# A change to a kernel

A Trainium2 kernel in raw Bass. Each change is traced through the code before it is run; then its result is given, and at the end why.

## The kernel

This version passes the check below. Parts that the changes do not touch are left out, as marked.

~~~python
import concourse.bass as bass
from concourse import mybir
from contextlib import ExitStack
fp32 = mybir.dt.float32
bf16 = mybir.dt.bfloat16
fp32r = mybir.dt.float32r
i32 = mybir.dt.int32
ALU = mybir.AluOpType
ACT = mybir.ActivationFunctionType
AX = mybir.AxisListType.X
P = 128
F = 128
H = 4
FH = F // H
U = 4
ROW0 = F + H
KW = F + 2 * H
KB = 3
VW = ROW0 + 1
GW = 160
BT = 6
# ... lines 22 to 39 left out
def gnn_kernel(nc, ins, out):
    N = ins["x"].shape[0]
    E = ins["src"].shape[0]
    NB = -(-N // P)
    LASTR = N - (NB - 1) * P
    NN = NB * P
# ... lines 46 to 51 left out
    JN = NB + 1
    NT = NB * JN
# ... lines 54 to 56 left out
    NBATCH = -(-NT // BT)
    BANKS = -(-NB // 4)
    BP = 4 * BANKS
    KGROUPS = -(-NB // KB)
# ... lines 61 to 67 left out
    REST = SETS - SB
# ... lines 69 to 71 left out
    HBANK = (BANKS + 1) // 2
    HNB = 4 * HBANK
    QBANK = HBANK // 2
    QNB = 4 * QBANK
    PIECES = [(0, QNB), (QNB, HNB), (HNB, NB)]
    ACT1 = range(0, HNB - 4)
    ACT2 = range(NB - (NB - HNB) // 2, NB)
    assert QNB and QNB <= ACT1[-1] and HNB < ACT2[0]
    def blocks(i):
        return range(4 * i, min(4 * i + 4, NB))
    def nodes(i):
        return slice(blocks(i)[0], blocks(i)[-1] + 1)
    def piece_of(i):
        return 0 if i < QBANK else 1 if i < HBANK else 2
# ... lines 86 to 102 left out
    def batch(k):
        return range(BT * k, min(BT * k + BT, NT))
# ... lines 105 to 118 left out
    with ctx:
        def sb(name, shape, dt=fp32):
            return ctx.enter_context(nc.sbuf_tensor(name, shape, dt))
        def sem(name):
            return ctx.enter_context(nc.semaphore(name))
# ... lines 124 to 137 left out
        X = sb("X", [P, NB, F])
        XT = sb("XT", [P, NN])
# ... lines 140 to 146 left out
        SUMS = big[:, AG_0:AG_0 + NB * VW].rearrange("p (b k) -> p b k", k=VW)
        SPLIT = big[:, AG_0:AG_0 + NB * ROW0]
        NX = big[:, NX_0:NX_0 + NN].rearrange("p (b f) -> p b f", f=F)
# ... lines 150 to 161 left out
        XH = xh_r[:, 0:NN].rearrange("p (b f) -> p b f", f=F)
        XL = xl_r[:, 0:NN].rearrange("p (b f) -> p b f", f=F)
# ... lines 164 to 185 left out
        CT = NREL * 4
        ohs = ring[:, 0:3 * (2 * OH1 + CT)].rearrange("p (r n) -> p r n", r=3)
        ohx = ring[:, 3840:3840 + 2 * (2 * OH1 + CT)].rearrange("p (r n) -> p r n", r=2)
        adj = ring[:, 6400:6400 + ABUF * 4 * P].rearrange("p (r n) -> p r n", r=ABUF)
        adjf = adjf_r[:, :].rearrange("p (r n) -> p r n", r=XBUF)
        identr = identr_r[:, :]
# ... lines 192 to 197 left out
        ohd = vo[:, 3 * BT * VW:3 * BT * (VW + P)].rearrange("p (r t k) -> p r t k", r=3, t=BT)
        adj3v = vo[:, 0:3 * ACH * 2 * P].bitcast(bf16).rearrange("p (r k n) -> p r k n", r=3, k=ACH)
        PAY = vo[:, 0:PAYS * JN * CW].bitcast(bf16).rearrange("p (r c k j) -> p r c k j", r=2, k=PAYS, j=JN)
        g_row = vo[:, 0:ROW0]
# ... lines 202 to 210 left out
        g_w = vo[:, 1230:1230 + H]
        g_idx = vo[:, 1242:1243].bitcast(i32)
        g_dix = vo[:, 1244:1245].bitcast(i32)
# ... lines 214 to 219 stand in the diff
        EWS = sb("EWS", [P, NT])
        SD = sb("SD", [P, 2, NCH])
        SI = vo[:, 0:2 * NCH].bitcast(i32).rearrange("p (k c) -> p k c", k=2)
# ... lines 223 to 232 left out
        iotam = sb("iotam", [P, P])
        iotab = sb("iotab", [P, P], bf16)
        pcol = sb("pcol", [P, 1])
        pcolm = sb("pcolm", [P, 1])
        ident = sb("ident", [P, P])
# ... lines 238 to 286 left out
        S = sb("S", [4, U, P])
# ... lines 288 to 301 left out
        wself = sb("wself", [P, NB, H])
# ... lines 303 to 317 left out
        rden = sb("rden", [P, NB, H])
        st = sb("st", [P, NB, 6])
        ma = sb("ma", [P, NB])
        mb = sb("mb", [P, NB])
        mean2 = sb("mean2", [P, NB])
        eps = sb("eps", [P, 1])
        rstd = sb("rstd", [P, NB])
        shift = sb("shift", [P, NB])
# ... lines 326 to 374 left out
        place_done = sem("place_done")
        slots_cp = sem("slots_cp")
# ... lines 377 to 386 left out
        sdp_ready = sem("sdp_ready")
        gen_ready = sem("gen_ready")
# ... lines 389 to 394 stand in the diff
        hots_src = sem("hots_src")
        hots_dst = sem("hots_dst")
        gathered_up = sem("gathered_up")
        scattered = sem("scattered")
        z_step = sem("z_step")
        z_ready = sem("z_ready")
# ... lines 401 to 408 stand in the diff
        rc_out = sem("rc_out")
        norm_act = sem("norm_act")
        norm_dve = sem("norm_dve")
        var_ready = sem("var_ready")
        std_ready = sem("std_ready")
        scale_ready = sem("scale_ready")
        xt_act = sem("xt_act")
        xt_dve = sem("xt_dve")
        xp_top = sem("xp_top")
        xp_rest = sem("xp_rest")
        xp_mid = sem("xp_mid")
        xp_low = sem("xp_low")
        pairs_ready = sem("pairs_ready")
# ... lines 422 to 426 left out
        identr_ready = sem("identr_ready")
# ... lines 428 to 441 left out
        upx = sem("upx")
# ... lines 443 to 461 left out
        g_self = sem("g_self")
# ... lines 463 to 475 left out
        def norm_wait(eng, n, piece=2):
            eng.wait_ge(norm_act, 3 * n - 2 + piece)
            if piece:
                eng.wait_ge(norm_dve, 2 * n - 2 + piece)
# ... lines 480 to 488 left out
        def batch_end(k):
            return min(BT * (k + 1), NT)
# ... lines 491 to 509 left out
        def _(sp):
# ... lines 511 to 618 left out
            for piece, (b0_, b1_) in enumerate(PIECES):
                norm_wait(sp, 5, piece)
                b1_ = min(b1_, NB - 1)
# ... lines 622 to 625 left out
        def _(pool):
            G = nc.gpsimd
            G.iota(iota_i[:, :], pattern=[[1, P]], base=0, channel_multiplier=0).then_inc(iotas, 1)
            G.iota(m16_i[:, :], pattern=[[0, P // 16], [1, 16]], base=0, channel_multiplier=0).then_inc(iotas, 1)
            G.iota(pcol_i[:, :], pattern=[[0, 1]], base=0, channel_multiplier=1).then_inc(iotas, 1)
            G.iota(thr_i[:, :], pattern=[[P, NB]], base=0, channel_multiplier=0).then_inc(iotas, 1)
            pool.wait_ge(consts, 1)
            G.memset(attr[MAIN:P, :], 0.0).then_inc(pool_consts, 1)
            pool.wait_ge(pool_consts, 1)
            G.memset(zeros[:, :], 0.0).then_inc(pool_consts, 1)
            G.memset(onesb[:, :], 1.0).then_inc(pool_consts, 1)
            G.memset(SLc[:, :, :, :], 0.0).then_inc(pool_consts, 1)
            G.memset(attrS[:, :, ATT:ATW], 1.0).then_inc(pool_consts, 1)
            pool.wait_ge(iotas, 4)
            G.tensor_copy(IJ[:, :], iota_i[:, 1:JN + 1]).then_inc(pool_consts, 1)
            G.tensor_copy(IB, iota_i[:, 1:NB + 1].unsqueeze(2).to_broadcast([P, NB, CW])).then_inc(pool_consts, 1)
            pool.wait_ge(base_ready, 1)
            pool.wait_ge(fields_ready, 1)
            for b in range(NB):
                at = pool.value_load(cbi[0:1, b:b + 1], min_val=0, max_val=NCH - CW)
                G.tensor_copy(Wk[:, b, :, :], comb[:, 0:2, bass.ds(at, CW)])
                G.tensor_copy(Wp[:, b, 0, :, :, :], comb[:, 2:5, bass.ds(at, CW)].rearrange("p k c -> p c k").unsqueeze(3).to_broadcast([P, CW, 3, 2])).then_inc(win_cp, 1)
            pool.wait_ge(attr_tr, 4)
            G.tensor_copy(IN, iota_i[:, :].unsqueeze(2).to_broadcast([P, P, CW])).then_inc(pool_consts, 1)
            for h in range(2):
                cs = slice(16 * HALF[h][0], 16 * (HALF[h][-1] + 1))
                pool.wait_ge(ew_act, 3 * h + 2)
                G.tensor_tensor(ewr[:, cs], EW[:, cs], ewp[:, 0, cs], ALU.subtract).then_inc(ew_sub, 1)
                pool.wait_ge(ew_act, 3 * h + 3)
                pool.wait_ge(ew_sub, 2 * h + 1)
                G.tensor_tensor(ewp[:, 2, cs], ewr[:, cs], ewp[:, 1, cs], ALU.subtract).then_inc(ew_sub, 1)
                pool.wait_ge(ew_sub, 2 * h + 2)
                for b in (range(0, EARLY), range(EARLY, NB))[h]:
                    at = pool.value_load(cbi[0:1, b:b + 1], min_val=0, max_val=NCH - CW)
                    G.tensor_copy(Wp[:, b, 1, :, :, :], ewp[:, :, bass.ds(at, CW)].rearrange("p k c -> p c k").unsqueeze(3).to_broadcast([P, CW, 3, 2])).then_inc(win_ew, 1)
            pool.wait_ge(place_done, NB)
            G.memset(vals[:, :, :, ROW0:VW], 1.0).then_inc(ones_col, 1)
            general = general_of(pool)
            def sums_gather(L):
                wide = ROW0 if L == 0 else F
                kind, ago = min(L, 1), max(L - 1, 0) * NCH
                with pool.Fori(0, NCH) as c:
                    pool.wait_ge(g_idxs[kind], c + (ago + 1))
                    pool.sem_inc(passed, 1)
                    G.indirect_dma_start(g_row[:, 0:wide], None, tab[L],
                                         bass.IndirectOffsetOnAxis(ap=g_idx[:, 0:1], axis=0)).then_inc(g_got[kind], 16)
                    if L == 0:
                        G.indirect_dma_start(g_nd, None, ndt,
                                             bass.IndirectOffsetOnAxis(ap=g_dix[:, 0:1], axis=0)).then_inc(g_got[kind], 16)
                    if L == 3:
                        G.indirect_dma_start(g_rel, None, ins["rel_emb"],
                                             bass.IndirectOffsetOnAxis(ap=g_dix[:, 0:1], axis=0)).then_inc(g_got[kind], 16)
            with pool.If(general == 1):
                pool.wait_ge(g_tab, 16)
                with pool.Fori(0, NCH) as c:
                    pool.wait_ge(g_max_i, c + 1)
                    pool.sem_inc(passed, 1)
                    G.indirect_dma_start(g_row, None, tab[0],
# ... lines 684 to 696 stand in the diff
            pool.wait_ge(cnt_ready, 1)
            for i in range(BANKS):
                s = nodes(i)
                n = len(blocks(i))
                pool.wait_ge(gathered_up, NT + NT * (i + 1) // (BANKS + 2))
                G.tensor_tensor(bias3[:, s, :], cnt[:, s].unsqueeze(2).to_broadcast([P, n, F]),
                                bmsg[:, :].unsqueeze(1).to_broadcast([P, n, F]), ALU.mult).then_inc(bias3_step, 1)
                pool.wait_ge(bias3_step, 2 * i + 1)
                G.tensor_tensor(bias3[:, s, :], bias3[:, s, :], bself[:, :].unsqueeze(1).to_broadcast([P, n, F]), ALU.add).then_inc(bias3_step, 1)
# ... lines 706 to 708 left out
            for i in range(BANKS):
                norm_wait(pool, 3, piece_of(i))
                G.tensor_tensor(T1[:, nodes(i), :], T1[:, nodes(i), :],
                                lng[:, :].unsqueeze(1).to_broadcast([P, len(blocks(i)), F]), ALU.mult).then_inc(g_done, 1)
# ... lines 713 to 715 left out
        KEY0 = REST - (-BANKS // 2)
        NSTEP = max(NB + 3, KEY0 + KGROUPS + 2)
        def turn_steps(n):
            return [m for m in (2 * (n - REST), 2 * (n - REST) + 1) if 0 <= m < BANKS]
        def key_steps(n):
            t = n - KEY0
            return [(part, t - part) for part in range(3) if 0 <= t - part < KGROUPS]
        key_at = {}
        for n in range(NSTEP):
# ... lines 725 to 730 stand in the diff
        def pieces_by(b):
            return 2 * SB * (b - 1) // (NB - 2) if b >= 2 else 0
        def row_step(q):
            return min(4 * q + 3, NB - 1) + 2
        def xt_wait(eng, n, i):
            if i < HBANK:
                eng.wait_ge(xt_dve, (n - 1) * HBANK + i + 1)
            else:
                eng.wait_ge(xt_act, (n - 1) * (BANKS - HBANK) + i - HBANK + 1)
        @block.scalar
        def _(act):
# ... lines 742 to 757 left out
            for k in range(2):
                act.wait_ge(edge_tr, k + 1)
                C.copy(SD[:, k, :].rearrange("p (g u) -> p u g", u=U), columns(5 + k)).then_inc(edge_cp, 1)
            act.wait_ge(edge_tr, 3)
            C.copy(TY[:, :].rearrange("p (g u) -> p u g", u=U), columns(7)).then_inc(edge_cp, 1)
            for k in range(4):
                act.wait_ge(attr_tr, 1 + k)
                C.copy(attrE.rearrange("p g (u k) -> p k u g", k=4)[:, k, :, :], columns(k)).then_inc(attr_cols, 1)
            act.wait_ge(attr_cols, 4)
            C.copy(attrS[:, :, 0:16], attrE).then_inc(part_act, 1)
            act.wait_ge(part_dve, 1)
            C.copy(attrS[:, :, 16:32], attrE).then_inc(part_act, 1)
            def heads_copy(k):
                act.wait_ge(w0_tr, k + 1)
                if k == 0:
                    C.copy(W0T[:, :], bank(3)[:, 0:F]).then_inc(w0_cp, 1)
                elif k == 1:
                    C.copy(W0[:, F:KW], bank(3)[:, F:F + 2 * H]).then_inc(w0_cp, 1)
                else:
                    C.copy(WmT[:, :], bank(3)[:, 2 * P:3 * P])
                    C.copy(WsT[:, :], bank(3)[:, 3 * P:4 * P]).then_inc(w0_cp, 1)
            def attr_copy(i):
# ... lines 780 to 782 left out
                C.copy(arT[0:ATK, i % 2, :], bankb(i % 2)[0:ATK, 0:GE]).then_inc(ar_cp, 1)
            def ew_sigmoid(h):
# ... lines 785 to 788 left out
                C.activation(sg, bank(4), ACT.Sigmoid, bias=be2[:, 0:1]).then_inc(sg_ready, 1)
# ... lines 790 to 795 left out
            def ew_parts(h):
                cs = slice(16 * HALF[h][0], 16 * (HALF[h][-1] + 1))
                act.wait_ge(ew_act, 3 * h + 1)
                C.copy(ewp[:, 0, cs], EW[:, cs]).then_inc(ew_act, 1)
                act.wait_ge(ew_sub, 2 * h + 1)
                C.copy(ewp[:, 1, cs], ewr[:, cs]).then_inc(ew_act, 1)
# ... lines 802 to 823 left out
            def slots_copy(b):
                act.wait_ge(place_done, b + 1)
                v = bank(5 + b % 2)[:, 0:3 * JN].rearrange("p (k j) -> p k j", j=JN)
                C.copy(SLr[:, :, b * JN:(b + 1) * JN], v[:, 0:2, :])
                C.copy(SLc[:, :, :, even_spot(b)], v).then_inc(slots_cp, 1)
            def key_part(part, i):
# ... lines 830 to 832 left out
                s = slice(b[0], b[-1] + 1)
                if part == 0:
                    if i == 0:
                        act.wait_ge(ew_mm, SETS)
# ... lines 837 to 842 stand in the diff
                if n < NB:
                    slots_copy(n)
                if n < REST:
                    hidden_piece(2 * (SB + n) + 1)
                for m in turn_steps(n):
                    act.wait_ge(xt_tr, m + 1)
                    C.copy(XT[:, cols(m)], bank(m % 4)[:, 0:width(m)]).then_inc(xt_ready, 1)
# ... lines 850 to 853 left out
                for q in range(BANKS):
                    if n == row_step(q):
                        act.wait_ge(row_tr, q + 1)
                        if q >= 2:
# ... lines 858 to 863 stand in the diff
                each = -(-NB * H // NBATCH)
                for n in range(k * each, min(k * each + each, NB * H)):
                    b, f = n // H, n % H
# ... lines 867 to 873 stand in the diff
                C.copy(SUMS[:, b, :], bank(6 + b % 2)[:, 0:VW]).then_inc(sums_cp, 1)
            for k in range(NBATCH):
                n = len(batch(k))
                act.wait_ge(z_ready, k + 1)
                if k >= 3:
# ... lines 879 to 884 stand in the diff
            for b in range(NB):
                if NBATCH <= ((b + 1) * JN - 1) // BT + 2:
                    sums_copy(b)
            general = general_of(act)
            with act.If(general == 1):
                act.wait_ge(g_nodes, 1)
                C.activation(wself[:, :, :], zz[:, :, :], ACT.Exp).then_inc(g_self, 1)
# ... lines 892 to 907 stand in the diff
                    C.copy(XT[:, cols(i)], PS[:, cols(i)]).then_inc(xt_act, 1)
            def split(n, src, ready):
                for i in range(BANKS + 1):
                    if i < BANKS:
                        ready(i)
                        C.copy(XP[:, nodes(i), 0, :], src[:, nodes(i), :]).then_inc(xp_top, 1)
                    if i:
# ... lines 915 to 924 stand in the diff
                w = even_width(q)
                act.wait_ge(crel_tr, q + 1)
                if q >= 2:
                    act.wait_ge(crel_out[q % 2], 16 * (q // 2))
                C.copy(crel[0:NREL, q % 2, 0:w], bank(7)[0:NREL, 0:w]).then_inc(crel_cp, 1)
            for q in range(BANKS):
                w = even_width(q)
                for b in range(NB):
# ... lines 933 to 935 left out
                        act.wait_ge(applied, s - XBUF + 1)
                    C.copy(adjf[:, s % XBUF, 0:w], bank(s % 3)[:, 0:w]).then_inc(adjf_cp, 1)
# ... lines 938 to 943 stand in the diff
                C.copy(crelT[:, q % 2, 0:w // 2], bank(5 + q % 2)[:, 0:w // 2]).then_inc(crelT_cp, 1)
            rel_rows(BANKS - 1)
            normalise(2, X)
            copy_xt(1)
            for i in range(BANKS):
                act.wait_ge(mm2_add, i + 1)
                C.activation(T1[:, nodes(i), :], NX[:, nodes(i), :], ACT.Silu).then_inc(silu2, 1)
            split(1, T1, lambda i: act.wait_ge(silu2, i + 1))
            with act.If(general == 1):
                act.wait_ge(g_tab, 64)
            for i in range(BANKS):
# ... lines 955 to 968 stand in the diff
                    to, raw = to_widen(act, s)
                    C.copy(to, raw).then_inc(wide_act, 1)
            normalise(5, X)
        @block.vector
        def _(dve):
            done = [0]
            V = nc.vector
            def link(instr):
                done[0] += 1
                instr.then_inc(dve_order, 1)
                dve.wait_ge(dve_order, done[0])
            def loose(instr):
                done[0] += 1
                instr.then_inc(dve_order, 1)
                return done[0]
            def settle():
                dve.wait_ge(dve_order, done[0])
# ... lines 986 to 988 left out
            V.memset(X[:, NB - 1, :], 0.0).then_inc(padded, 1)
# ... lines 990 to 995 left out
            dve.sem_inc(consts, 1)
# ... lines 997 to 1014 left out
            dve.sem_inc(consts, 1)
# ... lines 1016 to 1065 left out
            def heads():
# ... lines 1067 to 1082 left out
                V.scalar_tensor_tensor(b0p[:, :], b0h[:, 0, :], ident[0:3, 0:1], b0p[:, :], ALU.mult, ALU.add).then_inc(heads_ready, 1)
# ... lines 1084 to 1093 left out
            dve.sem_inc(we1_ready, 1)
# ... lines 1095 to 1099 left out
            V.tensor_tensor(attrS[:, :, 32:48], attrE, attrS[:, :, 16:32], ALU.subtract).then_inc(part_dve, 1)
# ... lines 1101 to 1115 left out
            link(V.scalar_tensor_tensor(jr[:, :, :], dg[:, :, :], float(JN), sbm, ALU.mult, ALU.subtract))
            link(V.tensor_tensor(jr[:, :, :], jr[:, :, :], ov[:, :, :], ALU.mult))
            link(V.tensor_tensor(jr2[:, :, :, :].rearrange("p b c t -> p (b c) t"),
                                 jr[:, :, :].rearrange("p b c -> p (b c)").unsqueeze(2).to_broadcast([P, NBC, 2]),
                                 sbm.rearrange("p b c -> p (b c)").unsqueeze(2).to_broadcast([P, NBC, 2]), ALU.add))
            def slot_weights(b):
                dve.wait_ge(slots_cp, b + 1)
                v = bank(5 + b % 2)[:, 3 * JN:6 * JN].rearrange("p (k j) -> p j k", k=3)
                V.tensor_reduce(EWS[:, b * JN:(b + 1) * JN], v, AX, ALU.add).then_inc(ews_done, 1)
            def edge_hots(h, k, turn):
                dve.wait_ge(row_in[k][h % RBUF], 16 * ((turn * NU + h) // RBUF + 1))
                if h >= OBUF:
                    dve.wait_ge(gathered_up, turn * NT + (h - OBUF + 1) * HT)
                raw = rows0 if turn == 0 and h < RBUF else rows
                V.tensor_scalar(ohT[:, k, h % OBUF, :], raw[:, k, h % RBUF, :], pcolm[:, 0:1], None, ALU.is_equal).then_inc(hots_src, 1)
# ... lines 1131 to 1140 stand in the diff
                return [h for h in range(NU) if first_need(h) == k]
            FIRST = [h for h in units_at(0) if HT * h < 2 * BT]
            dve.wait_ge(pool_consts, 8)
            for b in range(NB):
                if b >= 2:
                    dve.wait_ge(place_done, b - 1)
                m = loose(V.tensor_tensor(ohj[:, b % 2, :, :].rearrange("p c (h t) -> p c h t", t=2), IJ2.unsqueeze(1).to_broadcast([P, CW, PJ, 2]),
                                          jr2[:, b, :, :].unsqueeze(2).to_broadcast([P, CW, PJ, 2]), ALU.is_equal))
                loose(V.tensor_tensor(LO[:, b % 2, :, :], IN, lo[:, b, :].unsqueeze(1).to_broadcast([P, P, CW]), ALU.is_equal))
                dve.wait_ge(dve_order, m)
                dve.wait_ge(win_ew, b + 1)
                for half in range(2):
                    o = V.tensor_tensor(PAY[:, b % 2, :, 3 * half:3 * half + 3, :].rearrange("p c k (h t) -> p c k h t", t=2),
                                        ohj[:, b % 2, :, :].rearrange("p c (h t) -> p c h t", t=2).unsqueeze(2).to_broadcast([P, CW, 3, PJ, 2]),
# ... lines 1155 to 1163 left out
            dve.wait_ge(mm0_cp, key_at[0, KGROUPS - 1])
# ... lines 1165 to 1167 left out
            V.tensor_tensor(SDP[:, :, 2, :], sdr[:, :, :], SDP[:, :, 1, :], ALU.subtract).then_inc(sdp_ready, 1)
# ... lines 1169 to 1181 left out
            V.tensor_scalar(exq[:, :], ident[0:4 * H, 0:4 * H], exc[:, 0:1], None, ALU.mult).then_inc(ext_ready, 1)
# ... lines 1183 to 1191 left out
            V.scalar_tensor_tensor(wself[:, :, :], zz[:, :, :], SLOPE, zz[:, :, :], ALU.mult, ALU.max).then_inc(wself_in, 1)
# ... lines 1193 to 1196 left out
            def gathered(k, c0, c1):
                n = len(batch(k))
# ... lines 1199 to 1209 stand in the diff
                dve.wait_ge(gathered_up, batch_end(k))
                zk = z[:, k % 2, 0:n, :].rearrange("p (a i) h -> p a i h", a=a)
                V.tensor_reduce(zk, gathered(k, F, F + 4 * H).rearrange("p a i (t h) -> p a i h t", t=4), AX, ALU.add).then_inc(z_step, 1)
# ... lines 1213 to 1218 left out
                if k + 1 < NBATCH:
                    dst_hots(k + 1, 0)
                dve.wait_ge(w_ready, k + 1)
                va = vals[:, k % 3, 0:n, :].rearrange("p (a i) m -> p a i m", a=a)
# ... lines 1223 to 1230 stand in the diff
                into, wide = (big[:, AG_0:AG_0 + NB * VW], VW) if L == 0 else (AG, P)
                if L:
                    dve.wait_ge(ag_ready, L * BANKS)
# ... lines 1234 to 1242 left out
                with dve.Fori(0, NCH) as c:
# ... lines 1244 to 1253 left out
                    if L == 0:
                        V.tensor_tensor(g_z, g_row[:, F:ROW0], g_nd[:, 0:H], ALU.add).then_inc(g_step[kind], 1)
# ... lines 1256 to 1258 left out
                        V.tensor_tensor(g_lz, g_lz, g_nd[:, H:2 * H], ALU.subtract).then_inc(g_step[kind], 1)
# ... lines 1260 to 1262 left out
                        V.tensor_tensor(g_vals[:, 0:F].rearrange("p (h f) -> p h f", h=H), g_row[:, 0:F].rearrange("p (h f) -> p h f", h=H),
                                        g_vals[:, F:ROW0].unsqueeze(2).to_broadcast([P, H, FH]), ALU.mult).then_inc(g_step[kind], 1)
# ... lines 1265 to 1270 left out
                    with dve.Fori(0, NB) as w:
                        V.tensor_scalar(g_oh, iota[:, :], thr[:, bass.ds(w, 1)], SD[:, 1, bass.ds(c, 1)], ALU.add, ALU.is_equal).then_inc(g_step[kind], 1)
# ... lines 1273 to 1279 left out
            with dve.If(general == 1):
# ... lines 1281 to 1283 left out
                with dve.Fori(0, NCH) as c:
# ... lines 1285 to 1287 left out
                    for h in range(H):
                        V.tensor_scalar(g_dg[:, h, :], ident[:, :], g_row[:, F + h:F + h + 1], None, ALU.mult).then_inc(g_max, 1)
                    with dve.Fori(0, NB) as w:
                        V.tensor_scalar(g_oh, iota[:, :], thr[:, bass.ds(w, 1)], SD[:, 1, bass.ds(c, 1)], ALU.add, ALU.is_equal).then_inc(g_max, 1)
# ... lines 1292 to 1301 left out
                V.tensor_copy(nodeE[:, :, 0:H], sd[:, :, :]).then_inc(g_max, 1)
                dve.wait_ge(g_max, GM + 3)
                V.scalar_tensor_tensor(nodeE[:, :, H:2 * H], mx, SLOPE, mx, ALU.mult, ALU.max).then_inc(g_max, 1)
# ... lines 1305 to 1315 stand in the diff
            norms = [0]
            def pipeline(steps, between):
                marks, due = {}, []
                for t in range(BANKS + len(steps) - 1):
                    for k in reversed(range(len(steps))):
                        i = t - k
                        if 0 <= i < BANKS:
                            if k and marks[i, k - 1]:
                                dve.wait_ge(dve_order, marks[i, k - 1])
                            marks[i, k] = steps[k](i)
                            if k == len(steps) - 1:
                                due += between.get(i, [])
                            if due:
                                due.pop(0)()
            def stats(i):
                for b in blocks(i):
                    m = loose(V.bn_stats(st[:, b, :], NX[:, b, :]))
                return m
            def normalise(dst, *steps):
                norms[0] += 1
                n = norms[0]
                def apply(some):
                    for b in some:
                        o = V.tensor_scalar(dst[:, b, :], NX[:, b, :], rstd[:, b:b + 1], shift[:, b:b + 1], ALU.mult, ALU.add)
                    o.then_inc(norm_dve, 1)
                def variance(h):
                    s = slice(HNB * h, (HNB, NB)[h])
                    settle()
                    loose(V.tensor_tensor(ma[:, s], st[:, s, 1], st[:, s, 4], ALU.subtract))
                    loose(V.tensor_tensor(mean2[:, s], st[:, s, 1], st[:, s, 4], ALU.add))
                    loose(V.tensor_tensor(mb[:, s], st[:, s, 2], st[:, s, 5], ALU.add))
                    settle()
                    link(V.tensor_tensor(ma[:, s], ma[:, s], ma[:, s], ALU.mult))
                    V.scalar_tensor_tensor(mb[:, s], ma[:, s], 0.25 * F, mb[:, s], ALU.mult, ALU.add).then_inc(var_ready, 1)
                def scale(h):
                    s = slice(HNB * h, (HNB, NB)[h])
# ... lines 1352 to 1359 stand in the diff
                dve.wait_ge(scale_ready, 2 * n)
                apply(range(HNB, ACT2[0]))
            def copy_xt(n):
                for i in range(HBANK):
                    dve.wait_ge(xt_tr, BANKS * n + i + 1)
                    V.tensor_copy(XT[:, cols(i)], PS[:, cols(i)]).then_inc(xt_dve, 1)
            def split(n, src):
                def low(i):
                    dve.wait_ge(xp_mid, BANKS * (n - 1) + i + 1)
                    V.tensor_tensor(XP[:, nodes(i), 2, :], AG[:, cols(i)].rearrange("p (b f) -> p b f", f=F), XP[:, nodes(i), 1, :], ALU.subtract).then_inc(xp_low, 1)
                for i in range(BANKS):
                    dve.wait_ge(xp_top, BANKS * n + i + 1)
                    V.tensor_tensor(AG[:, cols(i)].rearrange("p (b f) -> p b f", f=F), src[:, nodes(i), :], XP[:, nodes(i), 0, :], ALU.subtract).then_inc(xp_rest, 1)
# ... lines 1373 to 1392 stand in the diff
                                d[:, 0, :].unsqueeze(1).to_broadcast([P, P, 4]), ALU.is_equal)
                n = len(even(q))
                V.tensor_tensor(buf[:, OH1:OH1 + n * P].rearrange("p (b n t) -> p b n t", b=n, t=2),
                                iotab[:, :].rearrange("p (n t) -> p n t", t=2).unsqueeze(1).to_broadcast([P, n, P // 2, 2]),
# ... lines 1397 to 1419 stand in the diff
            with dve.If(general == 1):
                sums(1)
            def relu_add(i):
                dve.wait_ge(post, i + 1)
                return loose(V.scalar_tensor_tensor(NX[:, nodes(i), :], psum4(i), 0.0, X[:, nodes(i), :], ALU.max, ALU.add))
            normalise(X, relu_add, stats)
            copy_xt(1)
            for i in range(BANKS):
                dve.wait_ge(mm2, i + 1)
                V.tensor_tensor(NX[:, nodes(i), :], psum4(i), bagg[:, :].unsqueeze(1).to_broadcast([P, len(blocks(i)), F]), ALU.add).then_inc(mm2_add, 1)
            split(1, T1)
            for i in range(BANKS):
                dve.wait_ge(silu2, i + 1)
                dve.wait_ge(xr, i + 1)
                V.tensor_tensor(NX[:, nodes(i), :], psum4(i), bu2[:, :].unsqueeze(1).to_broadcast([P, len(blocks(i)), F]), ALU.add).then_inc(xr_add, 1)
            loose(V.tensor_tensor(X[:, :, :], X[:, :, :], lnb[:, :].unsqueeze(1).to_broadcast([P, NB, F]), ALU.add))
            def sums_out2(q):
                dve.wait_ge(scattered, NT + JN * (blocks(q)[-1] + 1))
# ... lines 1438 to 1445 left out
            for k in range(NBATCH):
# ... lines 1447 to 1453 left out
                dve.wait_ge(gathered_up, NT + batch_end(k))
                t = batch(k)
                V.tensor_tensor(vals[:, k % 3, 0:n, 0:F].rearrange("p (a i) f -> p a i f", a=a), gathered(k, 0, F),
                                EWS[:, t[0]:t[-1] + 1].rearrange("p (a i) -> p a i", a=a).unsqueeze(3).to_broadcast([P, a, n // a, F]), ALU.mult).then_inc(vals_ready, 1)
# ... lines 1458 to 1511 left out
        def _(pe):
# ... lines 1513 to 1645 left out
            for n in range(NSTEP):
# ... lines 1647 to 1652 left out
                for m in turn_steps(n):
# ... lines 1654 to 1664 left out
                    if m == 0:
                        pe.wait_ge(w0_in, 16 * W0_LOADS)
                        T.transpose(bank(3)[:, 0:F], W0[:, 0:F], ident[:, :]).then_inc(w0_tr, 1)
# ... lines 1668 to 1671 left out
                    if m == 2:
# ... lines 1673 to 1675 left out
                        T.transpose(bank(3)[:, 3 * P:4 * P], Wsr[:, :], ident[:, :]).then_inc(w0_tr, 1)
# ... lines 1677 to 1688 left out
            def gather0(k):
                if k >= 3:
                    pe.wait_ge(vals_ready, k - 2)
                for i, t in enumerate(batch(k)):
# ... lines 1693 to 1695 left out
                    for part in range(3):
                        T.matmul(PS[:, to:to + ROW0], ohT[:, 0, h % OBUF, l * P:(l + 1) * P], KP[:, source(t), part, :],
                                 start=part == 0, stop=part == 2)
# ... lines 1699 to 1705 stand in the diff
                    if j == 0 and b >= 2:
                        pe.wait_ge(sums_cp, b - 1)
                    T.matmul(bank(6 + b % 2)[:, 0:VW], ohd[:, k % 3, i, :], vals[:, k % 3, i, :],
                             start=j == 0, stop=j == JN - 1).then_inc(scattered, 1)
            def node_extremes():
                pe.wait_ge(ext_ready, 1)
                pe.wait_ge(ew_act, 4)
                T.transpose(bank(4)[0:4 * H, 0:P], ext[:, :], ident[:, :]).then_inc(ext_tr, 1)
# ... lines 1714 to 1754 left out
            T.transpose(bank(7)[0:NB, 0:P], rc[:, :], ident[:, :]).then_inc(rc_tr, 1)
# ... lines 1756 to 1792 left out
            def apply1(s):
# ... lines 1794 to 1804 left out
                if b == NB - 1:
                    if q == 0:
                        pe.wait_ge(identr_ready, 1)
# ... lines 1808 to 1831 left out
            def x_transposed(n):
                for i in range(BANKS):
                    if i in (0, QBANK, HBANK):
                        norm_wait(pe, 2 * n, piece_of(i))
# ... lines 1836 to 1846 left out
            dense(mm2, lambda i: xt_wait(pe, 1, i), [(XT, Wagg[:, :])])
            dense(xr, lambda i: pe.wait_ge(mm2_add, i + 1), [(XT, Wres[:, :])])
            for i in range(BANKS):
                pe.wait_ge(xr_add, i + 1)
                T.matmul(PS[:, cols(i)], Wu1[:, 0, :], XT[:, cols(i)], start=True, stop=True).then_inc(upx, 1)
# ... lines 1852 to 1854 left out
            def gather2(k):
                if k >= 3:
                    pe.wait_ge(vals_ready, NBATCH + k - 2)
                for i, t in enumerate(batch(k)):
                    h, l = t // HT, t % HT
                    pe.wait_ge(hots_src, 2 * NU + h + 1)
                    to = spot(k, i)
                    for part in range(3):
                        o = T.matmul(PS[:, to:to + F], ohT[:, 0, h % OBUF, l * P:(l + 1) * P], XP[:, source(t), part, :],
# ... lines 1864 to 1870 stand in the diff
                    q = b // 4
                    if j == 0 and b % 4 == 0 and q >= 2:
                        pe.wait_ge(ag_ready, 1 * BANKS + q - 1)
                    T.matmul(bank(6 + q % 2)[:, (b % 4) * P:(b % 4 + 1) * P], vals[:, k % 3, i, 0:F], ohd[:, k % 3, i, :],
                             start=j == 0, stop=j == JN - 1).then_inc(scattered, 1)
            gather2(0)
            gather2(1)
            for k in range(NBATCH):
                if k + 2 < NBATCH:
# ... lines 1880 to 1896 left out
            dense(xr, lambda i: xt_wait(pe, 2, i), [(XT, WsT[:, :])])
            pe.wait_ge(xr_add, 2 * BANKS)
            pe.wait_ge(xp_rest, 3 * BANKS)
# ... lines 1900 to 1937 left out
~~~

## The check

Each version is built for the chip and then run in the instruction-level simulator with its race detector on. The run must end, and the outputs must be finite and agree with the reference within bounds. A version can fail by a data race, a semaphore race, a deadlock, NaN or inf, wrong values, a read of memory that it has not written, or a refusal by the build. The simulator fills memory that was never written with NaN and refuses most reads of bytes that still belong to an earlier tile. The race detector takes semaphore waits and drains, with what follows from them, as order. Queue order serves between TensorE's matmuls and transposes, except in the row-tile case below; on another engine it does not order a compute instruction's write after an earlier compute instruction's read, whatever the distance. It also counts as data races, when nothing orders them, two engines on one PSUM bank and 32-partition quadrant, reads included; two matmuls from different row tiles of one tiling mode into one bank and quadrant; and two Pool instructions in which different Q7 cores both read or both write the same 16 partitions, the cores being counted from each operand's start partition. A wait on an engine's compute instruction covers its earlier compute instructions. Most reads of SBUF or PSUM bytes last written under another tensor's name are refused, padding included.

## Change 1, to the kernel above

~~~diff
--- before.py
+++ after.py
@@ -214,6 +214,8 @@
         g_dcl = vo[:, 1246:1247]
         mx = vo[:, 1300:1300 + NB * H].rearrange("p (b h) -> p b h", h=H)
         nodeE = vo[:, 1410:1410 + NB * 2 * H].rearrange("p (b k) -> p b k", k=2 * H)
+        SLr2 = XT[:, 1152:1152 + NT].bitcast(bf16).rearrange("p (t d) -> p t d", d=2)
+        ohb = XT[:, 0:1152].bitcast(bf16).rearrange("p (r t k) -> p r t k", r=3, t=BT)
         SLc = sb("SLc", [P, 3, JN, BP], bf16)
         SLr = sb("SLr", [P, 2, NT], bf16)
         SLd = vo[:, 1700:1700 + JN * BP].bitcast(bf16).rearrange("p (j b t) -> p j b t", j=JN, t=2)
@@ -389,6 +391,7 @@
         wself_in = sem("wself_in")
         wself_ready = sem("wself_ready")
         wk_ready = sem("wk_ready")
+        own_done = sem("own_done")
         ones_col = sem("ones_col")
         dve_order = sem("dve_order")
         row_in = [[sem(f"row_in{k}_{r}") for r in range(RBUF)] for k in range(2)]
@@ -401,8 +404,7 @@
         w_ready = sem("w_ready")
         vals_ready = sem("vals_ready")
         sums_cp = sem("sums_cp")
-        div_done = sem("div_done")
-        x_added = sem("x_added")
+        hots_wide = sem("hots_wide")
         cnt_ready = sem("cnt_ready")
         rc_tr = sem("rc_tr")
         rc_cp = sem("rc_cp")
@@ -684,13 +686,11 @@
                                          bass.IndirectOffsetOnAxis(ap=g_idx[:, 0:1], axis=0)).then_inc(g_max_got, 16)
                 pool.wait_ge(g_tab, 32)
                 sums_gather(0)
-                pool.wait_ge(wk_ready, 1)
+                pool.wait_ge(wk_ready, BANKS)
+                pool.wait_ge(own_done, 1)
                 pool.wait_ge(g_self, 1)
                 G.tensor_tensor(NX.rearrange("p b (h f) -> p b h f", h=H), T0[:, :, 0:F].rearrange("p b (h f) -> p b h f", h=H),
                                 wself[:, :, :].unsqueeze(3).to_broadcast([P, NB, H, FH]), ALU.mult).then_inc(g_self, 1)
-            for i in range(BANKS):
-                pool.wait_ge(div_done, i + 1)
-                G.tensor_tensor(NX[:, nodes(i), :], NX[:, nodes(i), :], X[:, nodes(i), :], ALU.add).then_inc(x_added, 1)
             with pool.If(general == 1):
                 pool.wait_ge(g_tab, 48)
                 sums_gather(1)
@@ -725,6 +725,7 @@
             for step in key_steps(n):
                 key_at[step] = len(key_at) + 1
         KEYS = 3 * KGROUPS
+        TWICE = max(NB - 2, KEY0 + KGROUPS - 1)
         def hid(n):
             r = n % 8
             return kp[:, 2 * r * GE:2 * (r + 1) * GE].bitcast(fp32)
@@ -837,6 +838,16 @@
                     C.copy(T0[:, s, :], v[:, :, 0:ROW0])
                     C.copy(sd[:, s, :], v[:, :, ROW0:KW])
                 C.copy(KP[:, s, part, :], v[:, :, 0:ROW0]).then_inc(mm0_cp, 1)
+            def slots_twice(some):
+                ts = slice(some[0] * JN, (some[-1] + 1) * JN)
+                n = len(some) * JN
+                C.copy(SLr2[:, ts, :], SLr[:, 1, ts].unsqueeze(2).to_broadcast([P, n, 2])).then_inc(pairs_ready, 1)
+            def hots_widened(k, turn):
+                n = len(batch(k))
+                act.wait_ge(hots_dst, turn * NBATCH + k + 1)
+                if k >= 3:
+                    act.wait_ge(scattered, turn * NT + batch_end(k - 3))
+                C.copy(ohd[:, k % 3, 0:n, :], ohb[:, k % 3, 0:n, :]).then_inc(hots_wide, 1)
             for n in range(NSTEP):
                 if n < REST:
                     hidden_piece(2 * (SB + n))
@@ -858,6 +869,11 @@
                             act.wait_ge(row_out[q % 2], 16 * (q // 2))
                         m = len(blocks(q)) * JN
                         C.copy(rowsb[0:m, q % 2, :, :], bankb(7)[0:m, 0:2 * P].rearrange("p (k l) -> p k l", k=2)).then_inc(row_cp, 1)
+                if n == TWICE:
+                    slots_twice(range(0, NB - 1))
+            slots_twice(range(NB - 1, NB))
+            act.wait_ge(place_done, NB)
+            hots_widened(0, 0)
             act.wait_ge(wself_in, 1)
             C.activation(wself[:, :, :], wself[:, :, :], ACT.Exp, bias=negc[:, 0:1]).then_inc(wself_ready, 1)
             def own_values(k):
@@ -867,7 +883,7 @@
                     if n == 0:
                         act.wait_ge(wself_ready, 1)
                     o = C.activation(NX[:, b, f * FH:(f + 1) * FH], T0[:, b, f * FH:(f + 1) * FH], ACT.Copy, scale=wself[:, b, f:f + 1])
-                    if n == NB * H - 1:
+                    if f == H - 1 and (b % 4 == 3 or b == NB - 1):
                         o.then_inc(wk_ready, 1)
             def sums_copy(b):
                 act.wait_ge(scattered, (b + 1) * JN)
@@ -879,6 +895,8 @@
                     act.wait_ge(scattered, batch_end(k - 3))
                 C.activation(vals[:, k % 3, 0:n, F:ROW0], lz[:, k % 2, 0:n, :], ACT.Exp, bias=negc[:, 0:1]).then_inc(w_ready, 1)
                 own_values(k)
+                if k + 1 < NBATCH:
+                    hots_widened(k + 1, 0)
                 for b in range(NB):
                     if k == ((b + 1) * JN - 1) // BT + 2:
                         sums_copy(b)
@@ -892,16 +910,20 @@
                 with act.Fori(0, NCH) as c:
                     act.wait_ge(g_step[0], c * (7 + 2 * NB) + 8)
                     C.activation(g_vals[:, F:ROW0], g_lz, ACT.Exp).then_inc(g_exp, 1)
+            def deviations(n, h):
+                s = slice(*((0, HNB), (HNB, NB))[h])
+                act.wait_ge(var_ready, 2 * n - 1 + h)
+                C.activation(rstd[:, s], mb[:, s], ACT.Sqrt, bias=eps[:, 0:1], scale=1.0 / F).then_inc(std_ready, 1)
+            def scaled_rows(dst, some):
+                for b in some:
+                    o = C.activation(dst[:, b, :], NX[:, b, :], ACT.Identity, bias=shift[:, b:b + 1], scale=rstd[:, b:b + 1])
+                    if b in (QNB - 1, ACT1[-1], ACT2[-1]):
+                        o.then_inc(norm_act, 1)
             def normalise(n, dst):
-                for h, (b0_, b1_) in enumerate(((0, HNB), (HNB, NB))):
-                    act.wait_ge(var_ready, 2 * n - 1 + h)
-                    C.activation(rstd[:, b0_:b1_], mb[:, b0_:b1_], ACT.Sqrt, bias=eps[:, 0:1], scale=1.0 / F).then_inc(std_ready, 1)
+                for h in range(2):
+                    deviations(n, h)
                     act.wait_ge(scale_ready, 2 * n - 1 + h)
-                    for b in (ACT1, ACT2)[h]:
-                        o = C.activation(dst[:, b, :], NX[:, b, :], ACT.Identity, bias=shift[:, b:b + 1], scale=rstd[:, b:b + 1])
-                        if b == QNB - 1:
-                            o.then_inc(norm_act, 1)
-                    o.then_inc(norm_act, 1)
+                    scaled_rows(dst, (ACT1, ACT2)[h])
             def copy_xt(n):
                 for i in range(HBANK, BANKS):
                     act.wait_ge(xt_tr, BANKS * n + i + 1)
@@ -915,10 +937,17 @@
                         act.wait_ge(xp_rest, BANKS * n + i)
                         C.copy(XP[:, nodes(i - 1), 1, :], AG[:, cols(i - 1)].rearrange("p (b f) -> p b f", f=F)).then_inc(xp_mid, 1)
             C.copy(SLd, SLc[:, 1, :, :].unsqueeze(3).to_broadcast([P, JN, BP, 2])).then_inc(pairs_ready, 1)
-            normalise(1, X)
-            for i in range(BANKS):
-                norm_wait(act, 1, piece_of(i))
+            def round_rows(n, i):
+                norm_wait(act, n, piece_of(i))
                 C.copy(XH[:, nodes(i), :], X[:, nodes(i), :]).then_inc(xp_top, 1)
+            for h in range(2):
+                deviations(1, h)
+            act.wait_ge(scale_ready, 1)
+            for i in range(HBANK - 1):
+                scaled_rows(X, blocks(i))
+                round_rows(1, i)
+            act.wait_ge(scale_ready, 2)
+            scaled_rows(X, ACT2)
             act.wait_ge(rc_tr, 1)
             C.copy(crow[:, :], bank(7)[0:NB, 0:P]).then_inc(rc_cp, 1)
             def rel_rows(q):
@@ -938,6 +967,8 @@
                     if s >= ABUF:
                         act.wait_ge(adj_out[s % ABUF], 16 * (s // ABUF))
                     C.copy(adj[:, s % ABUF, 0:w], bank(s % 3)[:, 0:w]).then_inc(adj_cp, 1)
+                    if q == 0 and b % 2 == 0 and HBANK - 1 + b // 2 < BANKS:
+                        round_rows(1, HBANK - 1 + b // 2)
                     if q and b == 4:
                         rel_rows(q - 1)
                 act.wait_ge(rel_mm, (q + 1) * NB)
@@ -955,14 +986,17 @@
                 act.wait_ge(upx, i + 1)
                 act.wait_ge(xp_rest, BANKS + i + 1)
                 C.activation(T1f[:, cols(i)], PS[:, cols(i)], ACT.Identity, bias=bu1[:, 0:1]).then_inc(upx_cp, 1)
+            act.wait_ge(upx, BANKS)
+            slots_twice(range(0, NB))
+            for k in range(NBATCH):
+                hots_widened(k, 1)
             for i in range(BANKS):
                 act.wait_ge(up1_sum, i + 1)
                 C.activation(T1f[:, cols(i)], T1f[:, cols(i)], ACT.Silu).then_inc(up1_act, 1)
             normalise(3, T1)
             normalise(4, X)
             for i in range(BANKS):
-                norm_wait(act, 4, piece_of(i))
-                C.copy(XH[:, nodes(i), :], X[:, nodes(i), :]).then_inc(xp_top, 1)
+                round_rows(4, i)
             copy_xt(2)
             for s in range(BANKS * NB):
                 if on_act(s):
@@ -1131,10 +1165,12 @@
             def dst_hots(k, turn):
                 n = len(batch(k))
                 if k >= 3:
-                    dve.wait_ge(scattered, turn * NT + batch_end(k - 3))
+                    dve.wait_ge(hots_wide, turn * NBATCH + k - 2)
                 t = batch(k)
-                V.tensor_tensor(ohd[:, k % 3, 0:n, :], iotam[:, :].unsqueeze(1).to_broadcast([P, n, P]),
-                                SLr[:, 1, t[0]:t[-1] + 1].unsqueeze(2).to_broadcast([P, n, P]), ALU.is_equal).then_inc(hots_dst, 1)
+                dve.wait_ge(pairs_ready, 4 if turn else 1 + (t[-1] >= (NB - 1) * JN))
+                V.tensor_tensor(ohb[:, k % 3, 0:n, :].rearrange("p t (h d) -> p t h d", d=2),
+                                iotab[:, :].rearrange("p (h d) -> p h d", d=2).unsqueeze(1).to_broadcast([P, n, P // 2, 2]),
+                                SLr2[:, t[0]:t[-1] + 1, :].unsqueeze(2).to_broadcast([P, n, P // 2, 2]), ALU.is_equal).then_inc(hots_dst, 1)
             def first_need(h):
                 return max(0, (HT * h) // BT - 4)
             def units_at(k):
@@ -1199,11 +1235,32 @@
                 a = -(-n // 3)
                 v = PS[:, (k % 3) * 1024:(k % 3) * 1024 + 512 * a].rearrange("p (a m) -> p a m", a=a)
                 return v[:, :, 0:GW * min(n, 3)].rearrange("p a (i m) -> p a i m", m=GW)[:, :, :, c0:c1]
-            dve.wait_ge(place_done, NB - 1)
             dst_hots(0, 0)
             for h in units_at(0)[len(FIRST):]:
                 for f in range(2):
                     edge_hots(h, f, 0)
+            def divisors(i, s, after):
+                after(V.tensor_tensor(rden[:, s, :], SUMS[:, s, F:ROW0], wself[:, s, :], ALU.add))
+                after(V.reciprocal(rden[:, s, :], rden[:, s, :]))
+            def add_own(i, s, after):
+                after(V.tensor_tensor(NX[:, s, :], SUMS[:, s, 0:F], NX[:, s, :], ALU.add))
+            def divide(i, s, after):
+                h4 = NX[:, s, :].rearrange("p b (h f) -> p b h f", h=H)
+                after(V.tensor_tensor(h4, h4, rden[:, s, :].unsqueeze(3).to_broadcast([P, s.stop - s.start, H, FH]), ALU.mult))
+            def add_x(i, s, after):
+                after(V.tensor_tensor(NX[:, s, :], NX[:, s, :], X[:, s, :], ALU.add))
+            def row_stats(i, s, after):
+                for b in range(s.start, s.stop):
+                    after(V.bn_stats(st[:, b, :], NX[:, b, :]))
+            OWN = (divisors, add_own, divide, add_x, row_stats)
+            def own_from(i):
+                return ((blocks(i)[-1] + 1) * JN - 1) // BT + 3
+            def own_group(i, step):
+                if step == 0:
+                    dve.wait_ge(sums_cp, blocks(i)[-1] + 1)
+                    dve.wait_ge(wk_ready, i + 1)
+                if 0 <= step < len(OWN):
+                    OWN[step](i, nodes(i), loose if step == len(OWN) - 1 else link)
             for k in range(NBATCH):
                 n = len(batch(k))
                 a = -(-n // 3)
@@ -1223,8 +1280,12 @@
                 V.tensor_tensor(va[:, :, :, 0:F].rearrange("p a i (h f) -> p a i h f", h=H),
                                 gathered(k, 0, F).rearrange("p a i (h f) -> p a i h f", h=H),
                                 va[:, :, :, F:ROW0].unsqueeze(4).to_broadcast([P, a, n // a, H, FH]), ALU.mult).then_inc(vals_ready, 1)
-            dve.wait_ge(sums_cp, NB)
-            dve.wait_ge(wk_ready, 1)
+                for i in range(BANKS):
+                    own_group(i, k - own_from(i))
+            for i in range(BANKS):
+                for step in range(max(0, NBATCH - own_from(i)), len(OWN)):
+                    own_group(i, step)
+            dve.sem_inc(own_done, 1)
             def sums(L):
                 kind, K, past = min(L, 1), gen_own(L), gen_past(L)
                 each = 32 if L in (0, 3) else 16
@@ -1305,11 +1366,17 @@
                 dve.wait_ge(g_max, GM + 4)
                 V.tensor_tensor(zz[:, :, :], zz[:, :, :], nodeE[:, :, H:2 * H], ALU.subtract).then_inc(g_nodes, 1)
                 sums(0)
+                own_count = [2]
+                def in_turn(instr):
+                    own_count[0] += 1
+                    instr.then_inc(g_self, 1)
+                    dve.wait_ge(g_self, own_count[0])
                 dve.wait_ge(g_self, 2)
-            link(V.tensor_tensor(rden[:, :, :], SUMS[:, :, F:ROW0], wself[:, :, :], ALU.add))
+                for step in OWN:
+                    step(0, slice(0, NB), in_turn)
             loose(V.tensor_scalar(rc[:, :], SUMS[:, :, ROW0], 1.0, None, ALU.max))
             loose(V.tensor_scalar(cnt[:, :], SUMS[:, :, ROW0], 1.0, None, ALU.min))
-            link(V.reciprocal(rden[:, :, :], rden[:, :, :]))
+            settle()
             V.reciprocal(rc[:, :], rc[:, :]).then_inc(cnt_ready, 1)
             def psum4(i):
                 return PS[:, cols(i)].rearrange("p (b f) -> p b f", f=F)
@@ -1352,8 +1419,14 @@
                     dve.wait_ge(std_ready, 2 * n - 1 + h)
                     link(V.reciprocal(rstd[:, s], rstd[:, s]))
                     V.scalar_tensor_tensor(shift[:, s], mean2[:, s], -0.5, rstd[:, s], ALU.mult, ALU.mult).then_inc(scale_ready, 1)
-                pipeline(steps, {HBANK - 1: [lambda: variance(0), lambda: scale(0)]})
-                variance(1)
+                if steps:
+                    pipeline(steps, {HBANK - 1: [lambda: variance(0), lambda: scale(0)]})
+                    variance(1)
+                else:
+                    variance(0)
+                    variance(1)
+                    set_hots(0, NB, ohx[:, 0, :])
+                    scale(0)
                 dve.wait_ge(scale_ready, 2 * n - 1)
                 apply(range(ACT1[-1] + 1, HNB))
                 scale(1)
@@ -1373,20 +1446,6 @@
                     if i:
                         low(i - 1)
                 low(BANKS - 1)
-            def add_own(i):
-                return loose(V.tensor_tensor(NX[:, nodes(i), :], SUMS[:, nodes(i), 0:F], NX[:, nodes(i), :], ALU.add))
-            def divide(i):
-                h4 = NX[:, nodes(i), :].rearrange("p b (h f) -> p b h f", h=H)
-                V.tensor_tensor(h4, h4, rden[:, nodes(i), :].unsqueeze(3).to_broadcast([P, len(blocks(i)), H, FH]), ALU.mult).then_inc(div_done, 1)
-            def pause(i):
-                pass
-            def stats_after(sem_):
-                def step(i):
-                    dve.wait_ge(sem_, i + 1)
-                    return stats(i)
-                return step
-            normalise(X, add_own, divide, pause, stats_after(x_added))
-            V.tensor_copy(identr, ident[:, :]).then_inc(identr_ready, 1)
             def set_hots(q, j, buf):
                 d = SLc[:, :, j, 4 * q:4 * q + 4]
                 V.tensor_tensor(buf[:, 0:OH1].rearrange("p (n b) -> p n b", b=4), IN1[:, :, :],
@@ -1397,23 +1456,27 @@
                                 SLd[:, j, 4 * q:4 * q + n, :].unsqueeze(2).to_broadcast([P, n, P // 2, 2]), ALU.is_equal)
                 V.tensor_tensor(buf[:, 2 * OH1:2 * OH1 + CT].rearrange("p (n b) -> p n b", b=4), IN1[:, P - NREL:P, :],
                                 d[:, 2, :].unsqueeze(1).to_broadcast([P, NREL, 4]), ALU.is_equal).then_inc(ohs_ready, 1)
-            dve.wait_ge(pairs_ready, 1)
+            dve.wait_ge(pairs_ready, 3)
+            normalise(X)
+            V.tensor_copy(identr, ident[:, :]).then_inc(identr_ready, 1)
             def sums_out1(q):
                 dve.wait_ge(acc, q + 1)
                 V.tensor_copy(AG[:, even_cols(q)], bank(3 + q % 2)[:, 0:even_width(q)]).then_inc(ag_ready, 1)
             for q in range(BANKS):
                 if q >= 2:
                     dve.wait_ge(rel_mm, (q - 1) * NB)
-                set_hots(q, NB, ohx[:, q % 2, :])
+                if q:
+                    set_hots(q, NB, ohx[:, q % 2, :])
                 for b in range(NB):
                     s = q * NB + b
                     if s >= 3:
                         dve.wait_ge(rel_mm, s - 2)
                     set_hots(q, b, ohs[:, s % 3, :])
-                    if q == 0 and b == 1:
+                    if q == 0:
                         for i in range(BANKS):
-                            dve.wait_ge(xp_top, i + 1)
-                            V.tensor_tensor(XL[:, nodes(i), :], X[:, nodes(i), :], XH[:, nodes(i), :].bitcast(fp32), ALU.subtract).then_inc(xp_rest, 1)
+                            if b == min(1 + i, NB - 1):
+                                dve.wait_ge(xp_top, i + 1)
+                                V.tensor_tensor(XL[:, nodes(i), :], X[:, nodes(i), :], XH[:, nodes(i), :].bitcast(fp32), ALU.subtract).then_inc(xp_rest, 1)
                     if q and b == 4:
                         sums_out1(q - 1)
             sums_out1(BANKS - 1)
@@ -1699,7 +1762,7 @@
                     T.matmul(PS[:, to + ROW0:to + ROW0 + 3 * H], ohT[:, 1, h % OBUF, l * P:(l + 1) * P],
                              SDP[:, t // JN, :, :].rearrange("p t h -> p (t h)"), start=True, stop=True).then_inc(gathered_up, 1)
             def scatter0(k):
-                pe.wait_ge(hots_dst, k + 1)
+                pe.wait_ge(hots_wide, k + 1)
                 pe.wait_ge(vals_ready, k + 1)
                 for i, t in enumerate(batch(k)):
                     b, j = t // JN, t % JN
@@ -1864,7 +1927,7 @@
                                      start=part == 0, stop=part == 2)
                     o.then_inc(gathered_up, 1)
             def scatter2(k):
-                pe.wait_ge(hots_dst, NBATCH + k + 1)
+                pe.wait_ge(hots_wide, NBATCH + k + 1)
                 pe.wait_ge(vals_ready, NBATCH + k + 1)
                 for i, t in enumerate(batch(k)):
                     b, j = t // JN, t % JN
~~~

### Trace

1. Hunks in order.
 - Views SLr2 (`XT[:, 1152:1152+NT]`, bf16 pairs) and ohb (`XT[:, 0:1152]`, three bf16 one-hot slots) are laid over XT.
 - Semaphores own_done and hots_wide are added; div_done and x_added go.
 - Pool waits for wk_ready at BANKS and for own_done; its X add is removed.
 - TWICE is added. Act gains slots_twice (SLr to SLr2, pairs_ready) and hots_widened (ohb to ohd, hots_wide).
 - Act increments wk_ready once per bank of four blocks.
 - Act's normalise is split into deviations and scaled_rows, and round_rows is interleaved.
 - Act widens all turn 1 batches after upx.
 - dst_hots now writes ohb from iotab and SLr2.
 - DVE runs divide, add and statistics per bank inside the batch loop; the general branch repeats them.
 - DVE's first normalise loses its pipeline; set_hots(0, NB) moves in, and the XL subtractions are spread over b.
 - PE scatters wait for hots_wide.

2. Sizes. ohb is 3·6·128 = 2304 bf16, which is 1152 fp32 columns; SLr2 takes NT more. The assertion `QNB <= ACT1[-1]` needs HBANK at least 3, so NB is at least 17. At NB = 17, NT = 306 and the end is 1458, inside 2176; at NB = 20 it is 1572 of 2560. The views fit and start on 4-byte boundaries.

3. Is XT free when first overwritten? Part 0 of the last key group falls in step KEY0+KGROUPS-1, and TWICE is at least that. The wait inside key_part is left out, but it must precede the printed copies from that matmul's bank. DVE writes ohb only after pairs_ready reaches 1. Whether parts 1 and 2 read XT again is left out; no printed line does.

4. Is SLr complete when slots_twice reads it? The write is `C.copy(SLr[:, :, b * JN:(b + 1) * JN], v[:, 0:2, :])`, with slots_cp incremented on the SLc copy after it. The read is `C.copy(SLr2[:, ts, :], SLr[:, 1, ts]...)`, and slots_twice holds no wait. Both run on ScalarE. The Trainium skill states for the Vector engine that program order does not make a same-engine read after a write safe, and reports a stale ScalarE accumulator output too. The check counts semaphore waits and drains.

5. Does another wait supply that order? The first call covers blocks 0 to NB-2. If TWICE = NB-2, slots_copy(NB-2) is in the same step. Its place_done wait precedes the copy and says nothing of its completion. The printed indirect route is row_tr: Act waits for it at `row_step(q)`, which is the last block of the bank plus 2, so block NB-2 is reached at step NB (when NB % 4 = 1) or NB+1. With TWICE from NB-2 to NB-1 that wait comes too late; with TWICE at NB+1 or more it would serve, provided the left-out transposes wait for slots_cp. SETS and SB are left out, so TWICE has no number. The second call, block NB-1, follows step NB+1 and has the row_tr route. The first call remains open.

6. pairs_ready counts: 1 at TWICE, 2 after the loop, 3 at SLd, 4 at turn 1. dst_hots waits for 1, or 2 once a tile reaches block NB-1, and for 4 in turn 1; set_hots waits for 3. These agree.

7. Slots of ohb and ohd. Batch 3 in dst_hots waits for hots_wide 1, the widening of batch 0; the last batch waits for NBATCH-2. hots_widened(3) waits for scattered at batch_end(0). Act iteration k widens k+1, and DVE issued dst_hots(k+1) before waiting for w_ready k+1. PE's scatter0(k) waits for hots_wide k+1, met in Act iteration k-1. No cycle forms. `act.wait_ge(place_done, NB)` protects PAY, which shares vo with ohd.

8. Do iotab and iotam name the same values? SLc and SLr receive the same v, and passing set_hots compares iotab with SLd, a copy of SLc index 1. The one-hots agree.

9. Own groups. For NB = 20: JN = 21, NT = 420, NBATCH = 70. own_from(0) = 83//6+3 = 16, while Act copies block 3's sums in iteration 15. Own values run two per batch, so bank 0's 16 end in batch 7. For bank 4, own_from is 72, so all five steps run after the loop. Link orders the steps, and variance starts with settle. `dve.sem_inc(own_done, 1)` is a sequencer step, but Pool also waits for g_self, which follows g_nodes from a later DVE instruction, so NX reads are covered.

10. Does round_rows block on its own increment? For BANKS 5 or 6, HBANK = 3 and QBANK = 1. Trip i=0 scales rows 0 to 3, increments norm_act at 3 and waits for 1. Trip i=1 increments at row 7 and waits for 2, plus norm_dve 1 from DVE's rows 8 to 11. With QBANK = 2 (BANKS 7), i=0 would wait for an increment at row 7 that Act issues later, a deadlock. NB is not printed; mx is 110 columns wide before nodeE, so this stays a smaller doubt.

11. XL pacing for BANKS = 5. DVE at b=3 waits for xp_top 3, issued by Act after s=0; at b=4 for 4, after s=2; at b=5 for 5, after s=4. The hots for those s are issued earlier. PE's apply1 waits are left out.

12. Turn 1. Act waits for `upx` at BANKS before writing SLr2, so PE's XT reads are done. DVE reaches its batches after xr_add, which upx needs, so pairs_ready 4 arrives. up1_act is delayed, with no printed DVE wait on it. Later XT copies follow xt_tr, which comes after Act's norms.

13. Forecast. XT reuse, slot counts, own groups and the second turn close. What remains first is the unguarded SLr read in slots_twice at step TWICE: no printed wait orders it after slots_copy(NB-2) unless TWICE is as late as the row copies, and splitting off block NB-1 suggests an early TWICE. The deadlock of step 10 ranks below, as it needs BANKS 7 or more. A data race is the likelier outcome, with a pass close behind if TWICE is late.

Verdict before the run: it fails with a data race (chance of passing: 46 in 100).

### Result

The version failed with a data race.

~~~text
RaceCondition: Single-core race (core 0)
READ(SLr) without proper synchronization with prior op WRITE(SLr) which is Activation instruction #259, but this READ is only synchronized with Activation instructions through #257.
Prior Instruction I-2652 : ACT TensorCopy wait:S[place_done]>=24 out=[dt.bfloat16@SLr_set+598:[[1300, 128], [650, 2], [1, 26]]] in=[dt.float32@PS_set+3072:[[4096, 128], [1, 52]]] 
Current Instruction I-2658 : ACT TensorCopy out=[dt.bfloat16@XT_set+2304:[[6400, 128], [1, 1248]]] in=[dt.bfloat16@SLr_set+650:[[1300, 128], [1, 624], [0, 2]]]  update:S[pairs_ready]++1
  F
~~~

## Trying a fix

Steps 4 and 5 found it: the write at 598 is block 23 (23·26), the read at 650 spans 24·26 = 624; the message is cut after that. NB is 25, so BANKS 7 and QBANK 2 also make step 10's deadlock real; both need mending.

~~~diff
--- before.py
+++ after.py
@@ -840,4 +840,5 @@
                 C.copy(KP[:, s, part, :], v[:, :, 0:ROW0]).then_inc(mm0_cp, 1)
             def slots_twice(some):
+                act.wait_ge(slots_cp, some[-1] + 1)
                 ts = slice(some[0] * JN, (some[-1] + 1) * JN)
                 n = len(some) * JN
@@ -946,5 +947,6 @@
             for i in range(HBANK - 1):
                 scaled_rows(X, blocks(i))
-                round_rows(1, i)
+                for j in range(QBANK) if i == QBANK - 1 else range(max(i, QBANK), i + 1):
+                    round_rows(1, j)
             act.wait_ge(scale_ready, 2)
             scaled_rows(X, ACT2)
~~~

The SLc copy that increments `slots_cp` follows the SLr copy, so its count covers both, and later increments come from the same engine in order. Rows 0 to 7 are now scaled before banks 0 and 1 are rounded, so `norm_act` reaches 1; bank 2 follows row 11. The order of `xp_top` stays. The remaining risk lies in left-out lines: reuse of XT at step 23, and PE waits against the paced XL subtractions. A pass is somewhat likelier. Chance of passing: 66 in 100.

The patched version passed the check.

The run confirms that both edits together pass; it was not run on a chip. No run tested the rounding hunk alone or showed the deadlock that it mends, which rests on the code. The `slots_cp` wait cures the order. At this size the patch rounds banks 0 and 1 only after both are scaled; with QBANK at 1 it keeps the order of the change. ScalarE now waits for its own copy. The forecast's worries about XT reuse and PE's waits were guesses at left-out lines; the check found no fault there. The step 23 named before the run takes TWICE as NB-2; SETS and SB are left out, so the printed code does not show that step.

## Why change 1 failed

The deciding rule, from the check, is that semaphore waits and drains, with what follows from them, make order; the queue order of these two ScalarE copies did not serve. `place_done` shows that PE finished, not that the ScalarE copy did.

Before the change, dst_hots on VectorE read SLr; what ordered it after the ScalarE copies is not fully printed.

For the second fault the rule is that an engine cannot pass a wait for an increment that only its own later instruction makes.

Harm on a chip from the SLr read is unclear. The Trainium skill's VectorE page measures stale same-engine reads between consecutive VectorE operations and for a ScalarE accumulator output used as the next operation's scale. Here a plain ScalarE copy reads what another wrote, with at least the SLc copy between them, so those measurements do not settle this case.

The trace in hindsight. The forecast was right. Steps 4 and 5 decided it, down to block NB-2.

Step 7 is false at "the last batch waits for NBATCH-2": k = NBATCH-1 in `turn * NBATCH + k - 2` gives NBATCH-3 in turn 0, 106 of 109 here.

Step 10 held the deadlock back as "a smaller doubt" on 110 columns of mx, but 110 admits NB = 27. At this size round_rows(1, 0) waits for the increment at row 7, issued later by the same engine. The failing version has that deadlock by the code, though no run showed it, as the race was reported instead; the patched version scales rows 0 to QNB-1 first and lacks it.

Steps 3, 5 and 11 leaned on left-out lines; the early TWICE was a guess, settled by the race.

To carry over. When a change makes ScalarE or VectorE read a buffer that the same engine filled, look for a drain or a wait that follows from the filling instruction's completion. The wait may be on that instruction's own semaphore, on the increment of a later compute instruction of the same engine, or on an increment of another engine that had waited for it. A wait on the filling instruction's input does not order the read.
